# A change to a kernel

A Trainium2 kernel in Tile. Each change is traced through the code before it is run; then its result is given, and at the end why.

## The inputs

From the reference program:

~~~python
kernel_name = 'mk_flamingo_gated_d1_seqx_r4_b3d528'
~~~

The reference program's inputs, by name, type and shape:

~~~text
x: float32 [4, 512, 256]
ctx_1024: float32 [4, 512, 256]
g_xattn: float32 [1]
g_ffn: float32 [1]
L0_xattn_W_kv: float32 [256, 512]
L0_xattn_W_q: float32 [256, 256]
L0_xattn_W_proj: float32 [256, 256]
L0_xattn_b_proj: float32 [256]
L0_ffn_gate_w: float32 [8, 256]
L0_ffn_w_up: float32 [8, 768, 256]
L0_ffn_w_down: float32 [8, 256, 384]
L0_ffn_sg_gate: float32 [384, 256]
L0_ffn_sg_up: float32 [384, 256]
L0_ffn_sg_down: float32 [256, 384]
~~~

## The kernel

This version passes the check below.

~~~python
from contextlib import ExitStack
from itertools import islice
import concourse.bass as bass
import concourse.tile as tile
from concourse import mybir
from concourse.masks import make_identity
from concourse._compat import with_exitstack
F32 = mybir.dt.float32
FR = mybir.dt.float32r
BF = mybir.dt.bfloat16
I32 = mybir.dt.int32
U32 = mybir.dt.uint32
AF = mybir.ActivationFunctionType
ALU = mybir.AluOpType
AX = mybir.AxisListType
ENG = mybir.EngineType
PSUM = bass.MemoryType.PSUM
DRAM = bass.MemoryType.DRAM
P = 128
B, S, D = 4, 512, 256
H, HD = 16, 16
NT = S // P
GH = 4
NG = H // GH
E, F = 8, 384
N = B * S
RG = N + P
ROWS = E * RG + P
NSLOT = (2 * N) // P + E - 1
HT = S // 2
NB = {"mx": 3, "st": 2, "av": 1, "ms": 2}
LEAD = 24
STG = 5
RC = (0,)
RH = (0,)
TAIL = [2, 0, 2, 2, 2, 2, 1, 0, 0, 0, 0, 0, 1, 1, 1, 1, 1, 1, 0, 1, 1]
TURN = 3
LNB = 4
WARM = 60
D_POW, D_XN, D_LO, D_RK, D_MT, D_AVS, D_FIN, D_SIDE, D_LT, RATE = 2, 1, 3, 4, 2, 3, 5, 6, 2, 2
FEW = (2 * N) // P + E // 2
@with_exitstack
def kernel_body(
    ctx: ExitStack,
    tc: tile.TileContext,
    x: bass.AP,
    memT: bass.AP,
    g_x: bass.AP,
    g_f: bass.AP,
    wkv: bass.AP,
    wq: bass.AP,
    wp: bass.AP,
    bp: bass.AP,
    gateT: bass.AP,
    upT: bass.AP,
    dnT: bass.AP,
    sguT: bass.AP,
    sdT: bass.AP,
    out: bass.AP,
):
    nc = tc.nc
    class InOrder:
        def __init__(self, eng):
            self.eng = eng
        def __getattr__(self, name):
            f = getattr(self.eng, name)
            def call(*a, **k):
                i = f(*a, **k)
                tc.keep_in_program_order(i)
                return i
            return call
    tensor, scalar, vector = InOrder(nc.tensor), nc.scalar, nc.vector
    acts, vecs, gps = InOrder(nc.scalar), InOrder(nc.vector), InOrder(nc.gpsimd)
    const = ctx.enter_context(tc.tile_pool(name="const", bufs=1))
    dram = ctx.enter_context(tc.tile_pool(name="dram", bufs=1, space=DRAM))
    psum = ctx.enter_context(tc.tile_pool(name="psum", bufs=2, space=PSUM))
    def bank(tag, name):
        return psum.tile([P, 512], F32, tag=tag, name=name, bufs=NB[tag])
    def split(hi, lo, src, spare=None):
        if spare is not None:
            scalar.copy(spare, src)
        scalar.copy(hi, src)
        if spare is not None:
            nc.gpsimd.tensor_tensor(lo, spare, hi.bitcast(F32), ALU.subtract)
        else:
            vector.tensor_tensor(lo, src, hi.bitcast(F32), ALU.subtract)
    def part(hi, lo, src, eng, act=None):
        (act or scalar).copy(hi, src)
        eng.tensor_tensor(lo, src, hi.bitcast(F32), ALU.subtract)
    def mm3(ps, lh, ll, rh, rl, n, pause=0):
        k = 0
        for c in range(n):
            for a, r in ((lh, rh), (lh, rl), (ll, rh)):
                tensor.matmul(ps, a(c), r(c), start=(k == 0), stop=(k == 3 * n - 1))
                k += 1
                if pause and k % pause == 0 and k < 3 * n:
                    yield True
    def run(*gens):
        for g in gens:
            for _ in g:
                pass
    def chain(*gens):
        for g in gens:
            yield from g
    def idle(n):
        for _ in range(n):
            yield
    shx = ctx.enter_context(ExitStack())
    shp = shx.enter_context(tc.tile_pool(name="shp", bufs=1, side="right"))
    late = ExitStack()
    lp1 = late.enter_context(tc.tile_pool(name="lp1", bufs=1, side="right"))
    att = ExitStack()
    aw = att.enter_context(tc.tile_pool(name="aw", bufs=1))
    ap2 = att.enter_context(tc.tile_pool(name="ap2", bufs=2))
    ident = const.tile([P, P], F32, name="ident")
    make_identity(nc, ident)
    mhalf = const.tile([P, 1], F32, name="mhalf")
    nc.gpsimd.memset(mhalf, -0.5)
    WU = 2 * 2 * F
    WD = 3 * D
    sh = shp.tile([P, WU + WD], FR, name="sh")
    sl = shp.tile([P, WU + WD], FR, name="sl")
    wh = aw.tile([P, 2, 3 * D], FR, name="wh")
    wl = aw.tile([P, 2, 3 * D], FR, name="wl")
    ph = lp1.tile([P, 2, D], FR, name="ph")
    pl = lp1.tile([P, 2, D], FR, name="pl")
    gh = lp1.tile([P, 2, E], FR, name="gh")
    gl = lp1.tile([P, 2, E], FR, name="gl")
    tg = const.tile([P, 2], F32, name="tg")
    tgx = tg[:, 0:1]
    tgf = tg[:, 1:2]
    tgb = lp1.tile([P, D], F32, name="tgb")
    meta = const.tile([1, 2 * NSLOT + 1], I32, name="meta")
    rows_d = dram.tile([ROWS, 2], F32, name="rows_d")
    xn_d = dram.tile([RG, D], F32, name="xn_d")
    xt_d = [dram.tile([P, 2, 2, S], F32, name=f"xt_d{b}") for b in range(B)]
    x1_d = [dram.tile([P, NT, D], F32, name=f"x1_d{b}") for b in range(B)]
    state, early = {}, {}
    xin, cin, xtt, attns, dds = {}, {}, {}, {}, {}
    scatters = []
    wait = mybir.DependencyInfo(mybir.DependencyClass.Sync, mybir.DependencyReason.DATA)
    def load_x(b):
        xt = lp1.tile([P, NT, D], F32, tag="xt", name=f"xt_{b}", bufs=3)
        for i in range(2):
            InOrder(nc.sync).dma_start(
                out=xt[:, 2 * i : 2 * i + 2, :], in_=x[b, i * HT : (i + 1) * HT].rearrange("(t p) d -> p t d", p=P)
            )
        xin[b] = xt
    def load_c(b):
        ch = aw.tile([P, 2, S], FR, tag="ch", name=f"ch_{b}")
        cl = aw.tile([P, 2, S], FR, tag="cl", name=f"cl_{b}")
        ct = aw.tile([P, 2, S], F32, tag="ct", name=f"ct_{b}")
        InOrder(nc.sync).dma_start(out=ct, in_=memT[b].rearrange("(c p) n -> p c n", p=P))
        cin[b] = ch, cl, ct
    def load_w(src, nm, eng=None):
        w = src.shape[1]
        st = ap2.tile([P, 2, D], F32, tag="spare", name=f"w_{nm}", bufs=3)
        InOrder(eng or nc.sync).dma_start(out=st[:, :, :w], in_=src.rearrange("(c p) f -> p c f", p=P))
        return st[:, :, :w]
    def moments(xs, nm):
        st = lp1.tile([P, NT, 6], F32, tag="ln_st", name=f"lnst_{nm}", bufs=2)
        mv = lp1.tile([P, NT, 2], F32, tag="ln_mv", name=f"lnmv_{nm}", bufs=LNB)
        for t in range(NT):
            vecs.bn_stats(st[:, t, :], xs(t))
            if t:
                vecs.bn_aggr(mv[:, t - 1, :], st[:, t - 1, :])
            yield
        vecs.bn_aggr(mv[:, NT - 1, :], st[:, NT - 1, :])
        y = lp1.tile([P, NT], F32, tag="ln_y", name=f"lny_{nm}", bufs=LNB)
        gps.tensor_scalar(y, mv[:, :, 1], 1e-5, None, ALU.add)
        gps.tensor_tensor(y, y, mhalf.to_broadcast([P, NT]), ALU.pow)
        h = lp1.tile([P, NT], F32, tag="ln_h", name=f"lnh_{nm}", bufs=LNB)
        gps.tensor_tensor(h, mv[:, :, 0], y, ALU.mult)
        gps.tensor_scalar(h, h, -1.0, None, ALU.mult)
        early[nm] = h, y
    def layernorm(xs, outs, nm, vec, pool):
        st = lp1.tile([P, NT, 6], F32, tag="ln_st", name=f"lnst_{nm}", bufs=2)
        mv = lp1.tile([P, NT, 2], F32, tag="ln_mv", name=f"lnmv_{nm}", bufs=LNB)
        for t in range(NT):
            vec.bn_stats(st[:, t, :], xs(t))
            vec.bn_aggr(mv[:, t, :], st[:, t, :])
        y = lp1.tile([P, NT], F32, tag="ln_y", name=f"lny_{nm}", bufs=LNB)
        pool.tensor_scalar(y, mv[:, :, 1], 1e-5, None, ALU.add)
        pool.tensor_tensor(y, y, mhalf.to_broadcast([P, NT]), ALU.pow)
        yield
        for t in range(NT):
            vec.tensor_scalar(outs(t), xs(t), mv[:, t, 0:1], y[:, t : t + 1], ALU.subtract, ALU.mult)
    def spare(nm, on):
        return ap2.tile([P, S], F32, tag="spare", name=f"spare_{nm}", bufs=3) if on else None
    def halves_of(hi, lo, src, nm, relief):
        if relief:
            sp = spare(nm, True)
            acts.copy(sp, src)
            acts.copy(hi, src)
            nc.gpsimd.tensor_tensor(lo, sp, hi.bitcast(F32), ALU.subtract)
            yield
        else:
            acts.copy(hi, src)
            yield True
            vecs.tensor_tensor(lo, src, hi.bitcast(F32), ALU.subtract)
    def transposed(src, hi, lo, nm, paced=True):
        for c in range(2):
            ps = bank("ms", f"tp_{nm}_{c}")
            for t in range(NT):
                tensor.transpose(ps[:, t * P : (t + 1) * P], src(t, c), ident)
            if paced:
                yield from halves_of(hi[:, c, :], lo[:, c, :], ps, f"{nm}_{c}", c in RC)
            else:
                split(hi[:, c, :], lo[:, c, :], ps)
                yield
    vext, qst, kst = [], [], []
    for i in range(2):
        vext.append(aw.tile([P, NT, H, 32], F32, name=f"vext{i}"))
    for i in range(3):
        qst.append(aw.tile([P, 2, 2, S], FR, name=f"qst{i}"))
        kst.append(aw.tile([P, 2, S], FR, name=f"kst{i}"))
    def fill_stacks(i, eng):
        eng.memset(qst[i].bitcast(F32), 0.0)
        eng.memset(kst[i].bitcast(F32), 1.0)
    def fill_vext(i):
        gps.memset(vext[i][:, :, :, HD:32], 0.0)
        gps.memset(vext[i][:, :, :, HD : HD + 1], 1.0)
    def prep_c(b):
        ch, cl, ct = cin[b]
        for c in range(2):
            part(ch[:, c], cl[:, c], ct[:, c], nc.gpsimd, acts)
            yield
    def shift(b):
        gps.tensor_tensor(xin[b], xin[b], tgb.unsqueeze(1).to_broadcast([P, NT, D]), ALU.add)
    def norm(xs, outs, nm):
        if nm not in early:
            yield from moments(xs, nm)
            yield D_POW
        h, y = early[nm]
        for t in range(NT):
            acts.activation(outs(t), xs(t), AF.Identity, bias=h[:, t : t + 1], scale=y[:, t : t + 1])
            yield
        yield D_XN
    def prep_x(b):
        xt = xin[b]
        xn = aw.tile([P, NT, D], F32, tag="xn", name=f"xn_{b}")
        yield from norm(lambda t: xt[:, t, :], lambda t: xn[:, t, :], f"a{b}")
        nc.gpsimd.tensor_tensor(xt, xt, tgb.unsqueeze(1).to_broadcast([P, NT, D]), ALU.add)
        th = aw.tile([P, 2, S], FR, tag="th", name=f"th_{b}")
        tl = aw.tile([P, 2, S], FR, tag="tl", name=f"tl_{b}")
        xtt[b] = th, tl
        yield from transposed(lambda t, c: xn[:, t, c * P : (c + 1) * P], th, tl, f"x{b}")
        yield D_LO
    def values(b):
        ch, cl, _ = cin[b]
        for t in range(NT):
            ps = bank("ms", f"v_{b}_{t}")
            yield from mm3(
                ps[:, 0:D],
                lambda c: ch[:, c, t * P : (t + 1) * P],
                lambda c: cl[:, c, t * P : (t + 1) * P],
                lambda c: wh[:, c, 2 * D : 3 * D],
                lambda c: wl[:, c, 2 * D : 3 * D],
                2,
                3,
            )
            acts.copy(vext[b % 2][:, t, :, 0:HD], ps[:, 0:D].rearrange("p (h d) -> p h d", d=HD))
            yield
    def heads(n, sides=(1, 0), pinned=None, queue=None):
        b, j = n // 2, n % 2
        for side in sides:
            hi, lo = cin[b][:2] if side else xtt[b]
            ps = bank("ms" if n else "st", f"p_{n}_{side}")
            c0 = side * D + j * P
            yield from mm3(
                ps,
                lambda c: wh[:, c, c0 : c0 + P],
                lambda c: wl[:, c, c0 : c0 + P],
                lambda c: hi[:, c, :],
                lambda c: lo[:, c, :],
                2,
                2,
            )
            hl = ap2.tile([P, 2, S], FR, tag="hl", name=f"hl_{n}_{side}")
            if pinned:
                part(hl[:, 0, :], hl[:, 1, :], ps, *pinned)
            else:
                yield from halves_of(hl[:, 0, :], hl[:, 1, :], ps, f"h{n}_{side}", n > 1 and side in RH)
            dd = dram.tile([8, 48, S], F32, name=f"dd_{n}_{side}")
            dds[n, side] = dd
            for k, o in ((0, 0), (1, 0), (2, 1)) if side == 0 else ((0, 0), (2, 0), (1, 1)):
                (queue or nc.sync).dma_start(out=dd[:, k * HD : (k + 1) * HD], in_=hl[:, o, :].bitcast(F32))
            yield
    def stack(gg, sides=(1, 0), queue=None):
        n, o = gg // 2, GH * (gg % 2)
        q = qst[gg % 3].bitcast(F32)
        k = kst[gg % 3].bitcast(F32)
        for side in sides:
            src = dds[n, side][o : o + GH].rearrange("(i t) r n -> t r i n", t=2)
            for t in range(2):
                r = slice(64 * t, 64 * t + 48)
                (queue or nc.sync).dma_start(out=k[r] if side else q[r, :, t, :], in_=src[t])
    def maxima(groups):
        def finish(gg, mx):
            mps = bank("ms", f"mt_{gg}")
            tensor.transpose(mps[0 : GH * NT, 0:P], mx.rearrange("p h t -> p (h t)"), ident)
            mt = ap2.tile([GH * NT, P], FR, tag="mt", name=f"mtn_{gg}")
            acts.activation(mt, mps[0 : GH * NT, 0:P], AF.Copy, scale=-1.0)
            nc.sync.dma_start(out=qst[gg % 3].bitcast(F32)[P - 1 : P], in_=mt.bitcast(F32))
        prev = None
        for gg in groups:
            q, k = qst[gg % 3], kst[gg % 3]
            mx = ap2.tile([P, GH, NT], F32, tag="mx", name=f"mx_{gg}")
            for i in range(GH):
                for t in range(NT):
                    if prev is not None and (i, t) == (0, D_MT):
                        finish(*prev)
                        prev = None
                    ps = bank("mx", f"s_{gg}_{i}_{t}")
                    tensor.matmul(
                        ps,
                        q[0 : P - 1, i // 2, i % 2, t * P : (t + 1) * P],
                        k[0 : P - 1, i // 2, :],
                        start=True,
                        stop=True,
                    )
                    vecs.tensor_reduce(mx[:, i, t : t + 1], ps, AX.X, ALU.max)
                    yield
            prev = (gg, mx)
        for _ in range(D_MT):
            yield
        finish(*prev)
    def exact(gg):
        b, g = gg // NG, gg % NG
        q, k = qst[gg % 3], kst[gg % 3]
        if g == 0:
            attns[b] = lp1.tile([P, NT, D], F32, tag="attn", name=f"attn_{b}")
        av = None
        def avs(kt, et):
            for i in range(GH):
                tensor.matmul(
                    av[32 * i : 32 * i + 32, :],
                    vext[b % 2][:, kt, GH * g + i, :],
                    et[:, i, :],
                    start=(kt == 0),
                    stop=(kt == NT - 1),
                )
        prev = None
        for kt in range(NT):
            et = ap2.tile([P, GH, S], F32, tag="et", name=f"et_{gg}_{kt}")
            for i in range(GH):
                u = NT * kt + i
                if gg > 0 and u == D_AVS:
                    state["avs"]()
                if gg > 0 and u == D_FIN:
                    state["fin"]()
                more = gg == B * NG - 1 or (gg == B * NG - 2 and kt >= 2)
                ps = bank("mx" if more and i % 2 else "st", f"st_{gg}_{kt}_{i}")
                tensor.matmul(
                    ps, k[:, i // 2, kt * P : (kt + 1) * P], q[:, i // 2, i % 2, :], start=True, stop=True
                )
                acts.activation(et[:, i, :], ps, AF.Exp, scale=0.25)
                if i == 1:
                    if kt > 0:
                        if kt == 1:
                            av = bank("av", f"av_{gg}")
                        avs(kt - 1, prev)
                    elif gg > 0:
                        state["av"]()
                yield
            prev = et
        def last_av():
            avs(NT - 1, prev)
        def copy_av():
            av_s = ap2.tile([P, S], F32, tag="avs", name=f"avs_{gg}")
            acts.copy(av_s, av)
            state["av_s"] = av_s
        def fin():
            attn = attns[b]
            av_s = state["av_s"]
            ps = bank("ms", f"avt_{gg}")
            for t in range(NT):
                tensor.transpose(ps[:, t * P : (t + 1) * P], av_s[:, t * P : (t + 1) * P], ident)
            pv = ps.rearrange("p (n d) -> p n d", d=32)
            rc = ap2.tile([P, NT * GH], F32, tag="rc", name=f"rc_{gg}")
            vecs.reciprocal(rc, pv[:, :, HD])
            vecs.tensor_tensor(
                attn[:, :, g * 64 : (g + 1) * 64].rearrange("p t (h d) -> p t h d", d=HD),
                pv[:, :, 0:HD].rearrange("p (t h) d -> p t h d", t=NT),
                rc.rearrange("p (t h) -> p t h", t=NT).unsqueeze(3).to_broadcast([P, NT, GH, HD]),
                ALU.mult,
            )
        state["av"] = last_av
        state["avs"] = copy_av
        state["fin"] = fin
    def post(b):
        relief = b < B - 1
        acts_, vecs_ = (acts, vecs) if relief else (scalar, vector)
        attn = attns[b]
        x1 = xin[b]
        ah = lp1.tile([P, 2, S], FR, tag="ah", name=f"ah_{b}")
        al = lp1.tile([P, 2, S], FR, tag="al", name=f"al_{b}")
        yield from transposed(lambda t, c: attn[:, t, c * P : (c + 1) * P], ah, al, f"o{b}", relief)
        yield D_LO
        for t in range(NT):
            ps = bank("ms", f"o_{b}_{t}")
            yield from mm3(
                ps[:, 0:D],
                lambda c: ah[:, c, t * P : (t + 1) * P],
                lambda c: al[:, c, t * P : (t + 1) * P],
                lambda c: ph[:, c, :],
                lambda c: pl[:, c, :],
                2,
                3,
            )
            vecs_.scalar_tensor_tensor(x1[:, t, :], ps[:, 0:D], tgx, x1[:, t, :], ALU.mult, ALU.add)
            yield
        nc.sync.dma_start(out=x1_d[b], in_=x1)
        rt = lp1.tile([P, NT, D], F32, tag="rt", name=f"rt_{b}")
        if relief:
            yield from norm(lambda t: x1[:, t, :], lambda t: rt[:, t, :], f"f{b}")
        else:
            run(layernorm(lambda t: x1[:, t, :], lambda t: rt[:, t, :], f"f{b}", vector, nc.gpsimd))
        nc.sync.dma_start(out=xn_d[b * S : (b + 1) * S, :].rearrange("(t p) d -> p t d", p=P), in_=rt)
        ent = lp1.tile([P, NT, 2, 2], F32, tag="ent", name=f"ent_{b}")
        nc.gpsimd.iota(ent.bitcast(I32)[:, :, :, 0], pattern=[[P, NT], [0, 2]], base=b * S, channel_multiplier=1)
        if not relief:
            yield
        xh = lp1.tile([P, 2, 2, S], FR, tag="xh", name=f"xh_{b}")
        yield from transposed(lambda t, c: rt[:, t, c * P : (c + 1) * P], xh[:, 0], xh[:, 1], f"f{b}", relief)
        nc.sync.dma_start(out=xt_d[b], in_=xh.bitcast(F32))
        yield D_LO
        ps = bank("ms", f"lg_{b}")
        yield from mm3(
            ps[0:E, :],
            lambda c: gh[:, c, :],
            lambda c: gl[:, c, :],
            lambda c: xh[:, 0, c, :],
            lambda c: xh[:, 1, c, :],
            2,
            2,
        )
        ls = lp1.tile([E, S], F32, tag="ls", name=f"ls_{b}")
        acts_.copy(ls, ps[0:E, :])
        yield D_LT
        lt = bank("ms", f"lt_{b}")
        for t in range(NT):
            tensor.transpose(lt[:, t * E : (t + 1) * E], ls[:, t * P : (t + 1) * P], ident[0:E, 0:E])
        lg = lp1.tile([P, NT, E], F32, tag="lg", name=f"lgs_{b}")
        vecs_.tensor_copy(lg.rearrange("p t e -> p (t e)"), lt[:, 0 : NT * E])
        v8 = lp1.tile([P, NT, 8], F32, tag="v8", name=f"v8_{b}")
        i8 = lp1.tile([P, NT, 8], U32, tag="i8", name=f"i8_{b}")
        for t in range(NT):
            vecs_.max(v8[:, t, :], lg[:, t, :])
            vecs_.max_index(i8[:, t, :], v8[:, t, :], lg[:, t, :])
            if t == 1:
                yield
        yield
        ix = lp1.tile([P, NT, 2], F32, tag="ix", name=f"ix_{b}")
        vecs_.tensor_copy(ix, i8[:, :, 0:2])
        oh = lp1.tile([P, NT, 2, E], F32, tag="oh", name=f"oh_{b}")
        for c in range(2):
            vecs_.tensor_tensor(
                oh[:, :, c, :],
                iota8.unsqueeze(1).to_broadcast([P, NT, E]),
                ix[:, :, c].unsqueeze(2).to_broadcast([P, NT, E]),
                ALU.is_equal,
            )
        yield
        mb = lp1.tile([P, NT, E], BF, tag="mb", name=f"mb_{b}")
        vecs_.tensor_tensor(mb, oh[:, :, 0, :], oh[:, :, 1, :], ALU.add)
        for t in range(NT):
            i = b * NT + t
            vecs_.tensor_tensor(macc[:, i + 1, :], macc[:, i, :], mb[:, t, :], ALU.add)
        sm = lp1.tile([P, 3, NT], F32, tag="sm", name=f"sm_{b}")
        vecs_.tensor_tensor(sm[:, 0, :], v8[:, :, 1], v8[:, :, 0], ALU.subtract)
        acts_.activation(sm[:, 1, :], sm[:, 0, :], AF.Exp)
        yield D_RK
        rp = bank("ms", f"rk_{b}")
        tensor.matmul(rp[:, 0 : NT * E], tri, mb.rearrange("p t e -> p (t e)"), start=True, stop=False)
        tensor.matmul(
            rp[:, 0 : NT * E],
            ones_bf,
            macc[:, b * NT : (b + 1) * NT, :].rearrange("p t e -> p (t e)"),
            start=False,
            stop=True,
        )
        vecs_.tensor_scalar(sm[:, 2, :], sm[:, 1, :], 1.0, None, ALU.add)
        vecs_.reciprocal(sm[:, 0, :], sm[:, 2, :])
        vecs_.tensor_scalar(ent[:, :, 0, 1], sm[:, 0, :], tgf, None, ALU.mult)
        vecs_.tensor_tensor(ent[:, :, 1, 1], ent[:, :, 0, 1], sm[:, 1, :], ALU.mult)
        rk = lp1.tile([P, NT, E], F32, tag="rk", name=f"rks_{b}")
        vecs_.tensor_tensor(
            rk,
            rp[:, 0 : NT * E].rearrange("p (t e) -> p t e", e=E),
            ebase.unsqueeze(1).to_broadcast([P, NT, E]),
            ALU.add,
        )
        vecs_.tensor_tensor(oh, oh, rk.unsqueeze(2).to_broadcast([P, NT, 2, E]), ALU.mult)
        df = lp1.tile([P, NT, 2], F32, tag="df", name=f"df_{b}")
        vecs_.tensor_reduce(df, oh, AX.X, ALU.add)
        di = lp1.tile([P, NT, 2], I32, tag="di", name=f"di_{b}")
        vecs_.tensor_copy(di, df)
        for t in range(NT):
            for c in range(2):
                i = nc.gpsimd.indirect_dma_start(
                    out=rows_d,
                    out_offset=bass.IndirectOffsetOnAxis(ap=di[:, t, c : c + 1].bitcast(U32), axis=0),
                    in_=ent[:, t, c, :],
                    in_offset=None,
                    bounds_check=ROWS - 1,
                    oob_is_err=True,
                )
                tc.add_manual_dep(i.ins, state["pad"].ins.name, wait, reason="rows are filled once the pads lie there")
                tc.declare_no_dep(i.ins, group="rows", reason="no two scatters write the same row")
                tc.add_to_no_dep_group("rows", i.ins)
                scatters.append(i)
    def slot_table():
        cp = bank("ms", "cnt")
        tensor.matmul(cp[:, 0:E], ones_bf, macc[:, B * NT, :], start=True, stop=True)
        ci = lp1.tile([1, E], I32, name="ci")
        vector.tensor_scalar(ci, cp[0:1, 0:E], float(P - 1), None, ALU.add)
        cj = lp1.tile([1, E], I32, name="cj")
        vector.tensor_scalar(cj, ci, 7, None, ALU.logical_shift_right)
        nt = lp1.tile([1, E], F32, name="nt")
        vector.tensor_copy(nt, cj)
        cum = lp1.tile([1, E], F32, name="cum")
        vector.tensor_copy(cum, nt)
        for e in range(1, E):
            vector.tensor_tensor(cum[:, e : e + 1], cum[:, e - 1 : e], nt[:, e : e + 1], ALU.add)
        done = lp1.tile([1, NSLOT, E], F32, name="done")
        vector.tensor_tensor(done, cum.unsqueeze(1).to_broadcast([1, NSLOT, E]), slots, ALU.is_le)
        es = lp1.tile([1, NSLOT], F32, name="es")
        vector.tensor_reduce(es, done, AX.X, ALU.add)
        vector.tensor_tensor(done, done, nt.unsqueeze(1).to_broadcast([1, NSLOT, E]), ALU.mult)
        sb = lp1.tile([1, NSLOT], F32, name="sb")
        vector.tensor_reduce(sb, done, AX.X, ALU.add)
        vector.tensor_tensor(sb, slots[:, :, 0], sb, ALU.subtract)
        vector.tensor_scalar(sb, sb, float(P), None, ALU.mult)
        vector.scalar_tensor_tensor(sb, es, float(RG), sb, ALU.mult, ALU.add)
        vector.tensor_scalar(meta[:, 0:NSLOT], sb, float(E * RG), None, ALU.min)
        vector.tensor_copy(meta[:, 2 * NSLOT : 2 * NSLOT + 1], cum[:, E - 1 : E])
        vector.tensor_scalar(meta[:, NSLOT : 2 * NSLOT], es, float(E - 1), None, ALU.min)
        yield
    wk, wv, wq_ = slice(D, 2 * D), slice(2 * D, 3 * D), slice(0, D)
    ones_bf = const.tile([P, P], BF, name="ones_bf")
    vecs.memset(ones_bf, 1.0)
    ps = bank("ms", "warm")
    for _ in range(WARM):
        tensor.matmul(ps[:, 0:P], ones_bf, ones_bf, start=True, stop=True)
    load_x(0)
    stk = load_w(wkv[:, 0:D], "k")
    load_c(0)
    stq = load_w(wq, "q")
    load_x(1)
    stv = load_w(wkv[:, D : 2 * D], "v")
    load_x(2)
    sync = InOrder(nc.sync)
    sync.dma_start(out=tg[:, 0:1], in_=g_x.rearrange("(o c) -> o c", o=1).to_broadcast([P, 1]))
    sync.dma_start(out=tg[:, 1:2], in_=g_f.rearrange("(o c) -> o c", o=1).to_broadcast([P, 1]))
    sync.dma_start(out=tgb, in_=bp.rearrange("(o c) -> o c", o=1).to_broadcast([P, D]))
    fill_stacks(0, gps)
    xt = xin[0]
    xn = aw.tile([P, NT, D], F32, tag="xn", name="xn_0")
    ln = layernorm(lambda t: xt[:, t, :], lambda t: xn[:, t, :], "a0", vecs, gps)
    next(ln)
    part(wh[:, :, wk], wl[:, :, wk], stk, vecs, acts)
    run(ln)
    ch, cl, ct = cin[0]
    for c in range(2):
        part(ch[:, c], cl[:, c], ct[:, c], gps, acts)
    part(wh[:, :, wq_], wl[:, :, wq_], stq, vecs, acts)
    th = aw.tile([P, 2, S], FR, tag="th", name="th_0")
    tl = aw.tile([P, 2, S], FR, tag="tl", name="tl_0")
    xtt[0] = th, tl
    for c in range(2):
        ps = bank("ms", f"tp_x0_{c}")
        for t in range(NT):
            tensor.transpose(ps[:, t * P : (t + 1) * P], xn[:, t, c * P : (c + 1) * P], ident)
        part(th[:, c], tl[:, c], ps, vecs, acts)
    run(heads(0, (1,), (vecs, acts), sync), heads(0, (0,), (vecs, acts), sync))
    stack(0, (1, 0), sync)
    fill_stacks(1, gps)
    acts.activation(tg, tg, AF.Tanh)
    part(wh[:, :, wv], wl[:, :, wv], stv, vecs, acts)
    vecs.tensor_scalar(tgb, tgb, tgx, None, ALU.mult)
    run(moments(lambda t: xin[1][:, t, :], "a1"))
    fill_vext(0)
    stack(1, (1, 0), sync)
    fill_stacks(2, gps)
    shift(0)
    fill_vext(1)
    run(moments(lambda t: xin[2][:, t, :], "a2"))
    tri = const.tile([P, P], BF, name="tri")
    gps.affine_select(
        tri, ones_bf, pattern=[[1, P]], compare_op=ALU.is_gt, fill=0.0, base=0, channel_multiplier=-1
    )
    iota8 = lp1.tile([P, E], F32, name="iota8")
    gps.iota(iota8, pattern=[[1, E]], base=0, channel_multiplier=0, allow_small_or_imprecise_dtypes=True)
    ebase = lp1.tile([P, E], F32, name="ebase")
    gps.iota(ebase, pattern=[[RG, E]], base=0, channel_multiplier=0, allow_small_or_imprecise_dtypes=True)
    slots = lp1.tile([1, NSLOT, E], F32, name="slots")
    gps.iota(
        slots, pattern=[[1, NSLOT], [0, E]], base=0, channel_multiplier=0, allow_small_or_imprecise_dtypes=True
    )
    macc = lp1.tile([P, B * NT + 1, E], BF, name="macc")
    gps.memset(macc[:, 0, :], 0.0)
    def rest_of_start():
        stp, stg = load_w(wp, "p"), load_w(gateT, "g")
        yield 3
        part(ph, pl, stp, nc.gpsimd, acts)
        yield
        part(gh, gl, stg, nc.gpsimd, acts)
        yield
        nblk = ROWS // P
        zero = ap2.tile([P, D], F32, tag="avs", name="zero")
        nc.gpsimd.memset(zero, 0.0)
        nc.gpsimd.dma_start(out=out[N : N + P, :], in_=zero)
        nc.gpsimd.dma_start(out=xn_d[N : N + P, :], in_=zero)
        pad = ap2.tile([P, nblk, 2], I32, tag="avs", name="pad")
        nc.gpsimd.memset(pad, 0)
        nc.gpsimd.iota(pad[:, :, 0], pattern=[[1, nblk]], base=0, channel_multiplier=nblk)
        yield 2
        vecs.tensor_scalar(pad[:, :, 0], pad[:, :, 0], P - 1, None, ALU.bitwise_and)
        vecs.tensor_scalar(pad[:, :, 0], pad[:, :, 0], N, None, ALU.bitwise_or)
        state["pad"] = nc.gpsimd.dma_start(out=rows_d.rearrange("(p a) c -> p a c", p=P), in_=pad.bitcast(F32))
        yield 2
    def shared_weights():
        pieces = [(sguT, c * P, k * F, F) for c in range(2) for k in range(2)]
        pieces += [(sdT, f * P, 0, D) for f in range(3)]
        o = 0
        prev = None
        for src, r, c, w in pieces + [(None, 0, 0, 0)]:
            if src is not None:
                st = ap2.tile([P, F], F32, tag="sst", name=f"sst_{o}")
                nc.sync.dma_start(out=st[:, :w], in_=src[r : r + P, c : c + w])
            if prev:
                po, pw, ps = prev
                part(sh[:, po : po + pw], sl[:, po : po + pw], ps[:, :pw], nc.gpsimd, acts)
            if src is not None:
                prev = o, w, st
            o += w
            yield 3
    class Turns:
        def __init__(self):
            self.now, self.open, self.chains, self.credit = 0, None, [], 0
        def add(self, *gens, first=False):
            c = [chain(*gens), self.now]
            self.chains.insert(0 if first else len(self.chains), c)
            return c
        def turn(self):
            self.now += 1
            self.credit = min(self.credit + RATE, 2)
            due = [c for c in self.chains if c[1] <= self.now]
            if self.open:
                due = [self.open]
            while due and self.credit >= 1:
                self.take(due.pop(0))
                self.credit -= 1
                if self.open:
                    break
        def take(self, c):
            r = next(c[0], "end")
            self.open = c if r is True else None
            if r == "end":
                self.chains.remove(c)
            else:
                c[1] = self.now + 1 + (0 if r is True else r or 0)
        def finish(self, c):
            while c in self.chains:
                self.take(self.open or c)
    turns = Turns()
    first = turns.add(values(0), heads(1))
    m = maxima(range(B * NG))
    for k in range(LEAD):
        next(m)
        turns.turn()
    turns.finish(first)
    load_c(1)
    stack(2)
    posts = [post(b) for b in range(B)]
    def until(u):
        while turns.now < u:
            yield u - turns.now - 1
    later = [g for b in range(B - 1) for g in (until(LEAD + NG * NT * NT * (b + 1) + D_SIDE), posts[b])]
    side = turns.add(rest_of_start(), shared_weights(), *later)
    for gg in range(B * NG):
        b, g = gg // NG, gg % NG
        if g == 0:
            if b + 1 < B:
                pc = turns.add(prep_c(b + 1), first=True)
                px = turns.add(prep_x(b + 1), heads(2 * b + 2), values(b + 1), heads(2 * b + 3), first=True)
        for k, _ in enumerate(exact(gg)):
            next(m, None)
            turns.turn()
        if g == 2 and b + 1 < B:
            assert dds.get((2 * b + 2, 0)) is not None, "heads are late"
        if g == 3:
            if b + 1 < B:
                turns.finish(pc)
                turns.finish(px)
            if b + 1 == B:
                turns.finish(side)
            if b + 2 < B:
                load_c(b + 2)
                if b:
                    load_x(b + 2)
        if gg + 3 < B * NG:
            stack(gg + 3)
    class Item:
        pass
    def half_item(b, h):
        it = Item()
        it.nm = f"{b}{h}"
        it.ps = {}
        tok = slice(h * HT, (h + 1) * HT)
        def load_():
            it.xs = shp.tile([P, 2, 2, HT], FR, tag="xs", name=f"xs_{it.nm}", bufs=2)
            nc.sync.dma_start(out=it.xs.bitcast(F32), in_=xt_d[b][:, :, :, tok])
            it.x1 = shp.tile([P, 2, D], F32, tag="x1s", name=f"x1s_{it.nm}", bufs=2)
            nc.sync.dma_start(out=it.x1, in_=x1_d[b][:, 2 * h : 2 * h + 2, :])
        def up_(f):
            ps = bank("mx", f"gu_{it.nm}_{f}")
            for k in range(2):
                def w(t, c):
                    o = (2 * c + k) * F + f * P
                    return t[:, o : o + P]
                run(mm3(
                    ps[:, k * HT : (k + 1) * HT],
                    lambda c: w(sh, c),
                    lambda c: w(sl, c),
                    lambda c: it.xs[:, 0, c, :],
                    lambda c: it.xs[:, 1, c, :],
                    2,
                ))
            it.ps[f] = ps
        def gate_(f):
            ps = it.ps.pop(f)
            if f == 0:
                it.fh = fp.tile([P, 3, HT], FR, tag="fh", name=f"fh_{it.nm}")
                it.fl = fp.tile([P, 3, HT], FR, tag="fl", name=f"fl_{it.nm}")
            sg = fp.tile([P, HT], F32, tag="sg", name=f"sg_{it.nm}_{f}")
            scalar.activation(sg, ps[:, 0:HT], AF.Silu)
            hh = fp.tile([P, HT], F32, tag="hh", name=f"hh_{it.nm}_{f}")
            vector.tensor_tensor(hh, sg, ps[:, HT : 2 * HT], ALU.mult)
            scalar.copy(it.fh[:, f, :], hh)
            vector.tensor_tensor(it.fl[:, f, :], hh, it.fh[:, f, :].bitcast(F32), ALU.subtract)
        def down_(t):
            yp = bank("st", f"ys_{it.nm}_{t}")
            run(mm3(
                yp[:, 0:D],
                lambda f: it.fh[:, f, t * P : (t + 1) * P],
                lambda f: it.fl[:, f, t * P : (t + 1) * P],
                lambda f: sh[:, WU + f * D : WU + (f + 1) * D],
                lambda f: sl[:, WU + f * D : WU + (f + 1) * D],
                3,
            ))
            vector.scalar_tensor_tensor(it.x1[:, t, :], yp[:, 0:D], tgf, it.x1[:, t, :], ALU.mult, ALU.add)
            if t == 1:
                o = b * S + h * HT
                nc.sync.dma_start(out=out[o : o + HT, :].rearrange("(t p) d -> p t d", p=P), in_=it.x1)
        it.load, it.up, it.gate, it.down = load_, up_, gate_, down_
        return it
    def routed_item(s):
        it = Item()
        it.nm = f"r{s}"
        def load_():
            r0 = nc.values_load(meta[0:1, s : s + 1], engines=[ENG.SP], min_val=0, max_val=ROWS - P, skip_runtime_bounds_check_because="slot_table() keeps it in range")
            it.ent = fp.tile([P, 2], F32, tag="ent", name=f"ent_{it.nm}", bufs=6)
            i = nc.sync.dma_start(out=it.ent, in_=rows_d[bass.ds(r0, P), :])
            for j in scatters:
                tc.add_manual_dep(i.ins, j.ins.name, wait, reason="the list is complete")
            it.xg = fp.tile([P, D], F32, tag="xg", name=f"xg_{it.nm}", bufs=3)
            nc.gpsimd.indirect_dma_start(
                out=it.xg,
                out_offset=None,
                in_=xn_d,
                in_offset=bass.IndirectOffsetOnAxis(ap=it.ent[:, 0:1].bitcast(U32), axis=0),
                bounds_check=RG - 1,
                oob_is_err=True,
            )
        def expert():
            it.e = nc.values_load(
                meta[0:1, NSLOT + s : NSLOT + s + 1],
                engines=[ENG.PE],
                min_val=0,
                max_val=E - 1,
                skip_runtime_bounds_check_because="slot_table() keeps it in range",
            )
        def turn():
            tp = bank("ms", f"xt_{it.nm}")
            for c in range(2):
                tensor.transpose(tp[:, c * P : (c + 1) * P], it.xg[:, c * P : (c + 1) * P], ident)
            it.gx = shp.tile([P, 2, D], FR, tag="xs", name=f"gx_{it.nm}", bufs=2)
            split(it.gx[:, 0, :], it.gx[:, 1, :], tp[:, 0:D])
        def dyn(w, o, n):
            return w[:, bass.ds(it.e, 1), o : o + n].rearrange("p a f -> p (a f)")
        it.load = load_
        it.expert = expert
        it.turn = turn
        it.xh = lambda c: it.gx[:, 0, c * P : (c + 1) * P]
        it.xl = lambda c: it.gx[:, 1, c * P : (c + 1) * P]
        it.uh = lambda c, k: dyn(uh, (2 * c + k) * F, F)
        it.ul = lambda c, k: dyn(ul, (2 * c + k) * F, F)
        it.dw = lambda f, n: dw[:, bass.ds(it.e, 1), f, 0:n, :].rearrange("p a n d -> p (a n d)")
        def store(yp):
            yy = shp.tile([P, 2, D], F32, tag="x1s", name=f"yy_{it.nm}", bufs=2)
            y0, ys = yy[:, 0, :], yy[:, 1, :]
            scalar.activation(y0, yp[:, D : 2 * D], AF.Copy, scale=it.ent[:, 1:2])
            vector.scalar_tensor_tensor(ys, yp[:, 0:D], it.ent[:, 1:2], y0, ALU.mult, ALU.add)
            nc.gpsimd.indirect_dma_start(
                out=out,
                out_offset=bass.IndirectOffsetOnAxis(ap=it.ent[:, 0:1].bitcast(U32), axis=0),
                in_=ys,
                in_offset=None,
                bounds_check=RG - 1,
                oob_is_err=True,
                compute_op=ALU.add,
            )
        it.store = store
        return it
    def up(it):
        gp = bank("mx", f"g_{it.nm}")
        upp = bank("st", f"u_{it.nm}")
        for ps, k in ((gp, 0), (upp, 1)):
            run(mm3(ps[:, 0:F], it.xh, it.xl, lambda c: it.uh(c, k), lambda c: it.ul(c, k), 2))
        it.gu = gp, upp
    def gate(it):
        gp, upp = it.gu
        sg = fp.tile([P, F], F32, tag="sg", name=f"sg_{it.nm}")
        scalar.activation(sg, gp[:, 0:F], AF.Silu)
        it.hh = fp.tile([P, F], F32, tag="hh", name=f"hh_{it.nm}")
        vector.tensor_tensor(it.hh, sg, upp[:, 0:F], ALU.mult)
    def turn_h(it):
        tp = bank("ms", f"h_{it.nm}")
        for f in range(3):
            tensor.transpose(tp[:, f * P : (f + 1) * P], it.hh[:, f * P : (f + 1) * P], ident)
        it.fh = fp.tile([P, F], FR, tag="fh", name=f"fh_{it.nm}")
        it.fl = fp.tile([P, F], FR, tag="fl", name=f"fl_{it.nm}")
        split(it.fh, it.fl, tp[:, 0:F])
    def down(it):
        yp = bank("av", f"y_{it.nm}")
        for f in range(3):
            fs = slice(f * P, (f + 1) * P)
            tensor.matmul(yp, it.fh[:, fs], it.dw(f, 2), start=(f == 0), stop=(f == 2))
            if f < 2:
                tensor.matmul(yp[:, 0:D], it.fl[:, fs], it.dw(f, 1), start=False, stop=False)
                if f == 1:
                    fs = slice(2 * P, 3 * P)
                    tensor.matmul(yp[:, 0:D], it.fl[:, fs], it.dw(2, 1), start=False, stop=False)
        it.store(yp)
    halves = [half_item(b, h) for b in range(B) for h in range(2)]
    items = [routed_item(s) for s in range(NSLOT)]
    halves[0].load()
    halves[1].load()
    halves[0].up(0)
    state["av"]()
    halves[0].up(1)
    state["avs"]()
    state["fin"]()
    att.close()
    ew = ctx.enter_context(tc.tile_pool(name="ew", bufs=1, reuse_waits="tile"))
    fp = ctx.enter_context(tc.tile_pool(name="fp", bufs=2, reuse_waits="tile"))
    uh = ew.tile([P, E, WU], FR, name="uh")
    ul = ew.tile([P, E, WU], FR, name="ul")
    def pieces(kind):
        for e in range(E):
            for o in range(0, WU, F) if kind == "up" else range(3):
                st = fp.tile([P, F], F32, tag="stg", name=f"st_{kind}{e}_{o}", bufs=STG)
                state["turn"] = (state.get("turn", 0) + 1) % TURN
                eng = nc.gpsimd if state["turn"] == 0 else vector
                if kind == "up":
                    c, k = o // (2 * F), o % (2 * F)
                    nc.sync.dma_start(out=st, in_=upT[c * P : (c + 1) * P, e, k : k + F])
                    part(uh[:, e, o : o + F], ul[:, e, o : o + F], st, eng)
                else:
                    nc.sync.dma_start(out=st[:, :D], in_=dnT[e, o * P : (o + 1) * P, :])
                    part(dw[:, e, o, 0, :], dw[:, e, o, 1, :], st[:, :D], eng)
                yield
    halves[0].gate(0)
    halves[0].gate(1)
    tail = chain(posts[B - 1], slot_table())
    conv = pieces("up")
    done = set()
    def routed(what, j):
        if 0 <= j < len(items) and (what, j) not in done:
            done.add((what, j))
            f = {"up": up, "gate": gate, "turn_h": turn_h, "down": down}.get(what)
            if f is None:
                getattr(items[j], what)()
            else:
                f(items[j])
    units = []
    for i in range(len(halves) + 1):
        if i < len(halves):
            units += [(i, "up", f) for f in range(3)]
        if i:
            units += [(i - 1, "down", t) for t in range(2)]
    for step, (i, what, j) in enumerate(units[2:]):
        it = halves[i]
        if what == "up":
            it.up(j)
            it.gate(j)
            if j == 0 and i >= 1 and i + 1 < len(halves):
                halves[i + 1].load()
        else:
            it.down(j)
        for _ in range(TAIL[step] if step < len(TAIL) else 0):
            with tc.high_priority():
                next(tail, None)
        if step == len(TAIL):
            run(tail)
            late.close()
            dwp = ctx.enter_context(tc.tile_pool(name="dwp", bufs=1, reuse_waits="tile", side="right"))
            dw = dwp.tile([P, E, 3, 2, D], FR, name="dw")
            conv = chain(conv, pieces("down"))
            with tc.high_priority():
                for k in range(3):
                    routed("load", k)
        if (i, what, j) == (len(halves) - 1, "up", 2):
            routed("expert", 0)
            routed("turn", 0)
        for _ in islice(conv, 2):
            pass
    run(conv)
    def slots_of(lo, hi):
        for i in range(lo - 3, hi):
            for what, k in (
                ("turn_h", 0),
                ("load", 3),
                ("turn", 2),
                ("up", 1),
                ("gate", 1),
                ("expert", 2),
                ("down", 0),
            ):
                if i + k < hi:
                    routed(what, i + k)
    slots_of(0, FEW)
    rows = nc.values_load(meta[0:1, 2 * NSLOT : 2 * NSLOT + 1], min_val=0, max_val=NSLOT, skip_runtime_bounds_check_because="slot_table() keeps it in range")
    with tc.If(rows > FEW):
        slots_of(FEW, NSLOT)
def layout(inputs):
    import numpy as np
    n = {k: np.asarray(v) for k, v in inputs.items()}
    return {
        "x": n["x"],
        "memT": n["ctx_1024"].transpose(0, 2, 1),
        "g_x": n["g_xattn"],
        "g_f": n["g_ffn"],
        "wkv": n["L0_xattn_W_kv"],
        "wq": n["L0_xattn_W_q"],
        "wp": n["L0_xattn_W_proj"],
        "bp": n["L0_xattn_b_proj"],
        "gateT": n["L0_ffn_gate_w"].T,
        "upT": n["L0_ffn_w_up"].transpose(2, 0, 1),
        "dnT": n["L0_ffn_w_down"].transpose(0, 2, 1),
        "sguT": np.concatenate([n["L0_ffn_sg_gate"], n["L0_ffn_sg_up"]], axis=0).T,
        "sdT": n["L0_ffn_sg_down"].T,
    }
def kernel(**inputs):
    import numpy as np
    import concourse.bacc as bacc
    from concourse.bass_utils import run_bass_kernel_spmd
    nc = bacc.Bacc("TRN2", target_bir_lowering=False, num_devices=1)
    arrays, args = {}, []
    for name, a in layout(inputs).items():
        a = np.ascontiguousarray(a)
        arrays[f"in_{name}_dram"] = a
        args.append(nc.dram_tensor(f"in_{name}_dram", a.shape, mybir.dt.from_np(a.dtype), kind="ExternalInput").ap())
    args.append(nc.dram_tensor("out_0_dram", (RG, D), F32, kind="ExternalOutput").ap())
    with tile.TileContext(nc) as tc:
        kernel_body(tc, *args)
    r = run_bass_kernel_spmd(nc, [arrays], core_ids=[0])
    return r.results[0]["out_0_dram"][:N].reshape(B, S, D)
~~~

## The check

Each version is built for the chip and then run in the instruction-level simulator with its race detector on. The run must end, and the outputs must be finite and agree with the reference within bounds. A version can fail by a data race, a semaphore race, a deadlock, NaN or inf, wrong values, a read of memory that it has not written, or a refusal by the build. The simulator fills memory that was never written with NaN and refuses most reads of bytes that still belong to an earlier tile. Tile gives a tile its slot at its first write; tiles of one tag take their slots in the order in which the code first writes them, while other ready work may be reordered; a deadlock over slots is found when the kernel is built. The race detector takes semaphore waits and drains, with what follows from them, as order. Queue order serves between TensorE's matmuls and transposes, except in the row-tile case below; on another engine it does not order a compute instruction's write after an earlier compute instruction's read, whatever the distance. It also counts as data races, when nothing orders them, two engines on one PSUM bank and 32-partition quadrant, reads included; two matmuls from different row tiles of one tiling mode into one bank and quadrant; and two Pool instructions in which different Q7 cores both read or both write the same 16 partitions, the cores being counted from each operand's start partition. A wait on an engine's compute instruction covers its earlier compute instructions. Most reads of SBUF or PSUM bytes last written under another tensor's name are refused, padding included.

## Change 1, to the kernel above

~~~diff
--- before.py
+++ after.py
@@ -28,16 +28,16 @@
 ROWS = E * RG + P
 NSLOT = (2 * N) // P + E - 1
 HT = S // 2
-NB = {"mx": 3, "st": 2, "av": 1, "ms": 2}
+NB = {"mx": 2, "st": 3, "av": 1, "ms": 2}
 LEAD = 24
 STG = 5
-RC = (0,)
-RH = (0,)
+RC = (1, 0)
+RH = (1, 0)
 TAIL = [2, 0, 2, 2, 2, 2, 1, 0, 0, 0, 0, 0, 1, 1, 1, 1, 1, 1, 0, 1, 1]
 TURN = 3
 LNB = 4
 WARM = 60
-D_POW, D_XN, D_LO, D_RK, D_MT, D_AVS, D_FIN, D_SIDE, D_LT, RATE = 2, 1, 3, 4, 2, 3, 5, 6, 2, 2
+D_POW, D_XN, D_LO, D_RK, D_MT, D_AVS, D_FIN, D_SIDE, D_LT, D_SW, RATE = 2, 1, 3, 4, 2, 3, 5, 6, 2, 2, 1.5
 FEW = (2 * N) // P + E // 2
 @with_exitstack
 def kernel_body(
@@ -188,7 +188,13 @@
     def spare(nm, on):
         return ap2.tile([P, S], F32, tag="spare", name=f"spare_{nm}", bufs=3) if on else None
     def halves_of(hi, lo, src, nm, relief):
-        if relief:
+        if relief == 2:
+            sp = spare(nm, True)
+            acts.copy(sp, src)
+            nc.gpsimd.tensor_copy(hi, sp)
+            nc.gpsimd.tensor_tensor(lo, sp, hi.bitcast(F32), ALU.subtract)
+            yield
+        elif relief:
             sp = spare(nm, True)
             acts.copy(sp, src)
             acts.copy(hi, src)
@@ -204,7 +210,7 @@
             for t in range(NT):
                 tensor.transpose(ps[:, t * P : (t + 1) * P], src(t, c), ident)
             if paced:
-                yield from halves_of(hi[:, c, :], lo[:, c, :], ps, f"{nm}_{c}", c in RC)
+                yield from halves_of(hi[:, c, :], lo[:, c, :], ps, f"{nm}_{c}", RC[c])
             else:
                 split(hi[:, c, :], lo[:, c, :], ps)
                 yield
@@ -280,7 +286,7 @@
             if pinned:
                 part(hl[:, 0, :], hl[:, 1, :], ps, *pinned)
             else:
-                yield from halves_of(hl[:, 0, :], hl[:, 1, :], ps, f"h{n}_{side}", n > 1 and side in RH)
+                yield from halves_of(hl[:, 0, :], hl[:, 1, :], ps, f"h{n}_{side}", RH[side] if n > 1 else 0)
             dd = dram.tile([8, 48, S], F32, name=f"dd_{n}_{side}")
             dds[n, side] = dd
             for k, o in ((0, 0), (1, 0), (2, 1)) if side == 0 else ((0, 0), (2, 0), (1, 1)):
@@ -443,16 +449,21 @@
             tensor.transpose(lt[:, t * E : (t + 1) * E], ls[:, t * P : (t + 1) * P], ident[0:E, 0:E])
         lg = lp1.tile([P, NT, E], F32, tag="lg", name=f"lgs_{b}")
         vecs_.tensor_copy(lg.rearrange("p t e -> p (t e)"), lt[:, 0 : NT * E])
+        small = nc.gpsimd if relief else vector
         v8 = lp1.tile([P, NT, 8], F32, tag="v8", name=f"v8_{b}")
         i8 = lp1.tile([P, NT, 8], U32, tag="i8", name=f"i8_{b}")
         for t in range(NT):
             vecs_.max(v8[:, t, :], lg[:, t, :])
+        yield
+        for t in range(NT):
             vecs_.max_index(i8[:, t, :], v8[:, t, :], lg[:, t, :])
-            if t == 1:
-                yield
+        sm = lp1.tile([P, 3, NT], F32, tag="sm", name=f"sm_{b}")
+        small.tensor_tensor(sm[:, 0, :], v8[:, :, 1], v8[:, :, 0], ALU.subtract)
         yield
         ix = lp1.tile([P, NT, 2], F32, tag="ix", name=f"ix_{b}")
         vecs_.tensor_copy(ix, i8[:, :, 0:2])
+        acts_.activation(sm[:, 1, :], sm[:, 0, :], AF.Exp)
+        yield
         oh = lp1.tile([P, NT, 2, E], F32, tag="oh", name=f"oh_{b}")
         for c in range(2):
             vecs_.tensor_tensor(
@@ -461,15 +472,12 @@
                 ix[:, :, c].unsqueeze(2).to_broadcast([P, NT, E]),
                 ALU.is_equal,
             )
-        yield
         mb = lp1.tile([P, NT, E], BF, tag="mb", name=f"mb_{b}")
-        vecs_.tensor_tensor(mb, oh[:, :, 0, :], oh[:, :, 1, :], ALU.add)
+        small.tensor_tensor(mb, oh[:, :, 0, :], oh[:, :, 1, :], ALU.add)
         for t in range(NT):
             i = b * NT + t
-            vecs_.tensor_tensor(macc[:, i + 1, :], macc[:, i, :], mb[:, t, :], ALU.add)
-        sm = lp1.tile([P, 3, NT], F32, tag="sm", name=f"sm_{b}")
-        vecs_.tensor_tensor(sm[:, 0, :], v8[:, :, 1], v8[:, :, 0], ALU.subtract)
-        acts_.activation(sm[:, 1, :], sm[:, 0, :], AF.Exp)
+            small.tensor_tensor(macc[:, i + 1, :], macc[:, i, :], mb[:, t, :], ALU.add)
+        small.tensor_scalar(sm[:, 2, :], sm[:, 1, :], 1.0, None, ALU.add)
         yield D_RK
         rp = bank("ms", f"rk_{b}")
         tensor.matmul(rp[:, 0 : NT * E], tri, mb.rearrange("p t e -> p (t e)"), start=True, stop=False)
@@ -480,10 +488,6 @@
             start=False,
             stop=True,
         )
-        vecs_.tensor_scalar(sm[:, 2, :], sm[:, 1, :], 1.0, None, ALU.add)
-        vecs_.reciprocal(sm[:, 0, :], sm[:, 2, :])
-        vecs_.tensor_scalar(ent[:, :, 0, 1], sm[:, 0, :], tgf, None, ALU.mult)
-        vecs_.tensor_tensor(ent[:, :, 1, 1], ent[:, :, 0, 1], sm[:, 1, :], ALU.mult)
         rk = lp1.tile([P, NT, E], F32, tag="rk", name=f"rks_{b}")
         vecs_.tensor_tensor(
             rk,
@@ -491,9 +495,15 @@
             ebase.unsqueeze(1).to_broadcast([P, NT, E]),
             ALU.add,
         )
+        vecs_.reciprocal(sm[:, 0, :], sm[:, 2, :])
+        yield
+        small.tensor_scalar(ent[:, :, 0, 1], sm[:, 0, :], tgf, None, ALU.mult)
+        small.tensor_tensor(ent[:, :, 1, 1], ent[:, :, 0, 1], sm[:, 1, :], ALU.mult)
         vecs_.tensor_tensor(oh, oh, rk.unsqueeze(2).to_broadcast([P, NT, 2, E]), ALU.mult)
+        yield
         df = lp1.tile([P, NT, 2], F32, tag="df", name=f"df_{b}")
         vecs_.tensor_reduce(df, oh, AX.X, ALU.add)
+        yield
         di = lp1.tile([P, NT, 2], I32, tag="di", name=f"di_{b}")
         vecs_.tensor_copy(di, df)
         for t in range(NT):
@@ -635,7 +645,7 @@
             if src is not None:
                 prev = o, w, st
             o += w
-            yield 3
+            yield D_SW
     class Turns:
         def __init__(self):
             self.now, self.open, self.chains, self.credit = 0, None, [], 0
~~~

### Trace

1. The hunks, in order.
- `NB`: tag "mx" 3→2 banks, "st" 2→3. `RC`, `RH` become (1, 0). New `D_SW` = 2, and `RATE` goes 2→1.5.
- `halves_of`: a new `relief == 2` branch (gpsimd copy of `hi`).
- `transposed` and `heads` index `RC[c]` and `RH[side]`.
- `post`: `small` is gpsimd for b < 3. `max` and `max_index` are split into two loops. `sm`, `mb`, `macc` and two `ent` writes move to `small`. Three yields are added after the D_RK step.
- `shared_weights`: `yield 3` becomes `yield D_SW`.

2. PSUM: mx 2 + st 3 + av 1 + ms 2 = 8 banks, each [P,512] F32 = 2 KiB per partition. That equals the eight banks there are.

3. Relief values: `RC[0]=1` and `RC[1]=0` select what `c in (0,)` did. `RH[side] if n > 1 else 0` likewise gives relief for side 0 only. The `relief == 2` branch is never entered.

4. New gpsimd operands: `v8`, `oh`, `mb`, `macc`, `sm`, `ent` and `tgf` are all SBUF; `rp` and `lt` (PSUM) stay on `vecs_`. `sm[:, 2, :]` reads `sm[:, 1, :]` after the Exp one step earlier, and `reciprocal` reads `sm[:, 2, :]` after it is written. For b = 3 `small` is `vector`. Dependencies between these tiles are tracked, so each read has its writer.

5. `Turns` decides the order in which code is traced. Does the slower rate, with more yields, move a read past a slot's next tenant? The candidate is `attns[b] = lp1.tile(..., tag="attn")`, in a pool with bufs=1. attn_2 is first written by `fin` of gg=8, called in `exact(9)` at u=5. By then 24 + 16·9 + 5 = 173 turns are done. `post(1)` must trace its transposes of attn_1 by turn 173.

6. Scheduler rules: credit = min(credit+1.5, 2), and each take costs 1. A `True` opens the chain, ends the turn, and leaves only that chain in the next turn. A numeric yield v delays to now+1+v. The list order is px, pc, side.

7. First block (turns 25–88): side's takes in `rest_of_start` fall at 30, 34, 35, 36, 44. `shared_weights` takes are at 60, 63, 66, …, 81, and `until(94)` is reached at 84. Side is thus ready to start `post(0)` at 94. `heads(2)` finishes side 0 near turn 44, so the assertion "heads are late" holds there.

8. Block gg=4..7 (px for b=2 added at now=88).
- 89–93: px makes its four `xn` takes and the D_XN yield; pc takes at 89, 91, 93.
- 94: side traces `post(0)` c0. 95: px c0 and side c1 (`True`). 96: side D_LO → 100.
- 97–98: px c1, D_LO → 102. 100–101: side o_0.
- `heads` takes T,T,T,N,T,T,N,N. Only its eighth turn leaves room for side, so 102–108 are px alone, and 109 is px with side T. 110: side N.
- 111–118: `values` (T,N four times), px alone. 119–126: heads(5), side T at 126, N at 127. 128: px ends, side T; 129: side N.
- The four output blocks of `post(0)` are therefore traced at 101, 110, 127, 129.

9. `post(0)` continues alone: moments 130–133, D_POW at 134 → 137, outputs 137–140, D_XN at 141 → 143, c0 at 143, c1 at 144, D_LO at 145 → 149, logits T,T at 149–150, D_LT at 151 → 154.

10. Block gg=8 (px for b=3 added at now=152; "a3" is not in `early`, so its moments run here), with credit before takes:
- 153 (2): px, pc. 154 (1.5): px. 155 (2): px, pc. 156 (1.5): px. 157 (2): px D_POW → 160, pc ends. Side, due since 154, gets nothing.
- 158: side, max yield. 159: side, `max_index`. 160 (2): px, side `ix`/Exp. 161 (1.5): px. 162 (2): px, side `oh`/`mb`/`macc`, D_RK → 167.
- 163: px. 164: px D_XN → 166. 166: px c0. 167: px c1 `True`, which ends the turn. 168: px alone, D_LO → 172.
- 169, 170, 171: side spends three takes, ending at the three new yields.
- 172: px is first and opens heads(6); 172–178 are px alone. 179: px N, and side resumes at `di`, the scatters, and then c0 of `post(1)`.

11. Is the same count consistent with the passing code? With RATE 2, pc ends at 155. Side takes fall at 156, 157, 158, 159, with D_RK → 164. At 164 the take has no further yields, so it runs the scatters and c0 of `post(1)`; c1 comes at 165. Both are before 173. `yield 3` there only lengthened `shared_weights`, which still reached `until` at 92. The old order is sound, with about eight turns to spare.

12. In the changed code, `vecs.tensor_tensor(attn[:, :, g * 64 ...` for attn_2 is traced between turns 173 and 174, and the reads of attn_1 come at turns 179 and 180. The single "attn" slot is released only after all accessors of attn_1, which include those later transposes.

13. Could reordering rescue it? `vecs` and `tensor` are both `InOrder`. The attn_2 write waits for the `post(1)` transposes. Those stand on TensorE behind further `s_{gg}_{i}_{t}` matmuls of `maxima`. These need "mx" banks (now two) freed by `vecs.tensor_reduce`, which stands on VectorE behind the attn_2 write. `maxima` is only about 24 steps ahead of `exact`, so such matmuls lie between turns 174 and 179. The cycle closes: VectorE write → slot release → TensorE transpose → "mx" matmul → VectorE reduce → VectorE write.

14. Remaining places: `ent`, `sm` and `oh` stay within one `post` and follow its chain order. The banks fit. Nothing else is met before the slot cycle.

15. Forecast: the slower credit and the three extra yields push `post(1)` from turn 164 to 179, past the first write of attn_2 into attn_1's only slot. The order is fixed at trace time, so it holds on every schedule. A deadlock over slots is expected when the kernel is built.

Verdict before the run: it deadlocks (chance of passing: 4 in 100).

### Result

The version deadlocked.

~~~text
DeadlockException: Deadlock detected!
Tile ent_1_2827 (needed by I-2828, InstIota from kernel.py::427) is waiting for a slot of tag 'ent' of pool 'lp1' (bufs=1); all of that tag's slots are held by ent_0_1851.
Tile attn_2_1961 (needed by I-2236, InstTensorTensor from kernel.py::68) is waiting for a slot of tag 'attn' of pool 'lp1' (bufs=1); all of that tag's slots are held by attn_1_1183.
Tile s_10_3_3_2266 (needed by I-2267, InstMatmult from kernel.py::68) is waiting for a slot of tag 'mx' of pool 'psum' (bufs=2); all of that tag's slots are held by s_10_3_1_2245, s_10_3_2_2255.
If the tiles on a line above must be live at the same time, raise bufs= for their tag or give some of them another tag.
  line 977, in kernel: with tile.TileContext(nc) as tc:
~~~

## Trying a fix

Steps 5, 10 and 12 found it: attn_2 waits for the one 'attn' slot that attn_1 holds. Step 13's cycle accounts for s_10_3_3; ent_1 waits because ent_0's scatters are traced later still. A repair must trace post(b - 1)'s transposes before fin's write; a second buffer costs 4 KiB.

~~~diff
--- before.py
+++ after.py
@@ -403,4 +403,5 @@
         al = lp1.tile([P, 2, S], FR, tag="al", name=f"al_{b}")
         yield from transposed(lambda t, c: attn[:, t, c * P : (c + 1) * P], ah, al, f"o{b}", relief)
+        state["read"] = b
         yield D_LO
         for t in range(NT):
@@ -696,4 +697,6 @@
                 pc = turns.add(prep_c(b + 1), first=True)
                 px = turns.add(prep_x(b + 1), heads(2 * b + 2), values(b + 1), heads(2 * b + 3), first=True)
+        while g == 1 and b and state.get("read", -1) < b - 1:
+            turns.take(turns.open or side)
         for k, _ in enumerate(exact(gg)):
             next(m, None)
~~~

The loop acts before exact(9) and exact(13), at turns 168 and 232, and traces the pending takes until both transposes of attn_1 or attn_2 are placed. At exact(5) it finds them done. No chain is open at turn 168, and side's next take stays behind its D_LO delay. Banks and SBUF totals do not change. The risk left is a fault in the gpsimd operations that the deadlock hid. Chance of passing: 80 in 100.

The patched version passed the check.

The pass bears out the trace order as the cause; the patched version was not run on a chip. It cures the fault. At turns 168 and 232 the loop runs the tails of `post(0)` and `post(1)` on at once, so there it gives up the three new yields and, at 232, the rest of `D_RK`. A repair need not lie in the trace order, as the try has it: a second attn slot, where 4 KiB more per partition fits, would also free attn_2 from waiting for attn_1. No run tested turn 232 alone.

## Why change 1 failed

The rule is that a tile takes its slot at its first write, and the slot passes on only once the last use of the old tile is done; the check states the first part, and `InOrder` turns trace order into engine order. Before the change the second transpose of attn_1 was traced at turn 165, eight turns ahead of the write that needed its slot.

On a chip. The build stops while the instructions are being ordered, so no program exists and nothing reaches a chip.

The trace in hindsight. The forecast was right. Steps 10, 12 and 13 decided it: the turn count to 179, the attn_2 write after 173 turns, and the cycle, two of whose waits the message shows.

Step 12 is false in "the reads of attn_1 come at turns 179 and 180". At turn 180 px opens `values(3)`, which holds turns 180 to 187, and `heads(7)` holds 188 to 194. The second transpose is traced at 195. This only lengthens the delay.

Step 14 left the wait of `ent_1` on `ent_0` unfollowed across the two posts; the message lists it. The failing run settles that reordering does not rescue the version, and the patched version shows that nothing behind the slot cycle fails the check.

To carry over. When a change alters the pacing of interleaved generators or adds yields, recount for every tag whether the last use of the tile whose slot is needed is still traced before the first write of the new one, wherever in-order streams tie the two together.
